# A change to a kernel

A Trainium2 kernel in raw Bass. Each change is traced through the code before it is run; then its result is given, and at the end why.

## The inputs

From the reference program:

~~~python
kernel_name = 'mk_macaron_d1_jaxref_r8_c379bd'
_drawn_inputs = setup_inputs
def setup_inputs(seed: int=0):
    np.random.seed(seed)
    _w = jnp.asarray
    def _L0_attn_setup():
        import jax, jax.numpy as jnp
        import numpy as np
        import math
        DIM = 128
        NUM_HEADS = 16
        HEAD_DIM = DIM // NUM_HEADS
        MAX_BIAS = 8.0
        SCALE = HEAD_DIM ** (-0.5)
        def _alibi_slopes(n):
            def pow2(n):
                start = 2.0 ** (-2.0 ** (-(math.log2(n) - 3)))
                return [start * start ** i for i in range(n)]
            if math.log2(n).is_integer():
                return pow2(n)
            c = 2 ** math.floor(math.log2(n))
            return pow2(c) + _alibi_slopes(2 * c)[0::2][:n - c]
        def _rotate_half(t):
            t1, t2 = jnp.split(t, 2, axis=-1)
            return jnp.concatenate([-t2, t1], axis=-1)
        key = jax.random.key(seed)
        k1, k2, k3, k4 = jax.random.split(key, 4)
        B, N, C = (2, 256, DIM)
        x = jax.random.normal(k1, (B, N, C), dtype=jnp.float32)
        qkv_w = jax.random.normal(k2, (3 * C, C), dtype=jnp.float32) * C ** (-0.5)
        proj_w = jax.random.normal(k3, (C, C), dtype=jnp.float32) * C ** (-0.5)
        proj_b = jax.random.normal(k4, (C,), dtype=jnp.float32) * 0.01
        slopes = jnp.asarray(np.array(_alibi_slopes(NUM_HEADS), dtype=np.float32))
        return {'x': x, 'qkv_w': qkv_w, 'proj_w': proj_w, 'proj_b': proj_b, 'slopes': slopes}
    _L0_attn_in = _L0_attn_setup()
    def _L0_ffn_setup():
        import jax, jax.numpy as jnp
        import numpy as np
        D = 128
        F = 352
        E = 8
        TOP_K = 2
        key = jax.random.key(seed)
        ks = jax.random.split(key, 6)
        std = 0.02
        x = jax.random.normal(ks[0], (2, 256, D), dtype=jnp.float32)
        router_w = jax.random.normal(ks[1], (D, E), dtype=jnp.float32) * std
        w1 = jax.random.normal(ks[2], (E, D, F), dtype=jnp.float32) * std
        v1 = jax.random.normal(ks[3], (E, D, F), dtype=jnp.float32) * std
        w2 = jax.random.normal(ks[4], (E, F, D), dtype=jnp.float32) * std
        bias = jnp.zeros((D,), dtype=jnp.float32)
        return {'x': x, 'router_w': router_w, 'w1': w1, 'v1': v1, 'w2': w2, 'bias': bias}
    _L0_ffn_in = _L0_ffn_setup()
    _d = {'L0_attn_x': _L0_attn_in['x'], 'L0_attn_qkv_w': _L0_attn_in['qkv_w'], 'L0_attn_proj_w': _L0_attn_in['proj_w'], 'L0_attn_proj_b': _L0_attn_in['proj_b'], 'L0_attn_slopes': _L0_attn_in['slopes'], 'L0_ffn_router_w': _L0_ffn_in['router_w'], 'L0_ffn_w1': _L0_ffn_in['w1'], 'L0_ffn_v1': _L0_ffn_in['v1'], 'L0_ffn_w2': _L0_ffn_in['w2'], 'L0_ffn_bias': _L0_ffn_in['bias']}
    _x0 = _d['L0_attn_x']
    _d['L0_attn_x'] = jax.random.normal(jax.random.fold_in(jax.random.key(seed), 1), (8, 256, 128), dtype=_x0.dtype)
    del _x0
    return _d
def setup_inputs(seed=0):
    import zlib
    import numpy as np
    out = dict(_drawn_inputs(seed))
    spreads = {'L0_ffn_bias': (0.0, 0.1)}
    factors = {'L0_attn_proj_b': 5.756,
     'L0_ffn_router_w': 8.0,
     'L0_ffn_w1': 8.0,
     'L0_ffn_v1': 8.0,
     'L0_ffn_w2': 8.0}
    for name, (base, spread) in spreads.items():
        noise = np.random.default_rng([zlib.crc32(name.encode()), seed]).standard_normal(out[name].shape)
        drawn = base * np.exp(spread * noise) if base else spread * noise
        out[name] = jnp.asarray(drawn.astype(out[name].dtype))
    for name, factor in factors.items():
        out[name] = (out[name] * factor).astype(out[name].dtype)
    return out
~~~

## The kernel

This version passes the check below. Parts that the changes do not touch are left out, as marked.

~~~python
from contextlib import ExitStack
import concourse.bass as bass
from concourse import mybir
F32 = mybir.dt.float32
F32R = mybir.dt.float32r
BF16 = mybir.dt.bfloat16
U32 = mybir.dt.uint32
I32 = mybir.dt.int32
ALU = mybir.AluOpType
ACT = mybir.ActivationFunctionType
AX = mybir.AxisListType
B, N, D = 8, 256, 128
P = 128
TB = N // P
NT = B * TB
H, HD = 16, 8
E, F = 8, 352
EPS = 1e-5
REG = B * N + 2 * P
NB = (2 * B * N + E * (P - 1)) // P
GS = 3
NG = NB // GS
SPARE = NB - 2 * B * N // P
BLOCK_ROWS = E * REG // P + SPARE
# ... lines 25 to 34 stand in the diff
CHUNKS = [(4, 4), (2, 8)]
S1_SLOTS = [2, 2, 2, 2, 2, 2, 1, 1, 1, 1, 0, 0, 0, 0, 0, 0]
S1_FIRST = [sum(S1_SLOTS[:s]) for s in range(16)]
def macaron(nc, x, small_w, w1, v1, w2, ffn_bias, proj_b, slopes, ident, dist, dist_t, rope, expert_ids,
            far, ones_rows, out):
    ctx = ExitStack()
    with ctx:
        ctx.enter_context(nc.allow_low_precision(reason="exact splits"))
        def sb(name, shape, dt=F32):
            return ctx.enter_context(nc.sbuf_tensor(name, shape, dt))
        def sem(name):
            return ctx.enter_context(nc.semaphore(name))
        def sems(name, n):
            return [ctx.enter_context(nc.semaphore(f"{name}{i}")) for i in range(n)]
        xres = sb("xres", [P, NT, D])
# ... lines 50 to 52 left out
        stage = sb("stage", [P, RING * TB * 4 * N])
        stage_up = stage[:, 0:E * 2 * F].rearrange("p (e f) -> p e f", e=E)
        dist_sb, dist_t_sb = stage[:, E * 2 * F:E * 2 * F + P], stage[:, E * 2 * F + P:E * 2 * F + 2 * P]
        far_v = stage[0:H, 0:2 * N].rearrange("p (s n) -> p s n", s=2)
# ... lines 57 to 64 stand in the diff
        idn, idn_r = sb("idn", [P, P]), sb("idn_r", [P, P], F32R)
        xbT_hi = [sb(f"xbT_hi{i}", [P, GS * P], F32R) for i in range(2)]
# ... lines 67 to 90 stand in the diff
        slope_col = sb("slope_col", [H, 1])
        ids = sb("ids", [P, TB, E])
        bst = sb("bst", [P, NT, 6])
        mv = sb("mv", [P, NT, 2])
        rstd = sb("rstd", [P, NT])
        nmr = sb("nmr", [P, NT])
        mhalf = sb("mhalf", [P, 4])
        top = sb("top", [P, NT, 8])
        ix = sb("ix", [P, 4, 8], U32)
# ... lines 100 to 108 stand in the diff
        pos = sb("pos", [P, 2, NT], U32)
        wts = [sb(f"wts{r}", [P, NT, 2]) for r in range(2)]
        ex = sb("ex", [P, NT, 8])
        sm, rs = sb("sm", [P, NT]), sb("rs", [P, NT])
        nm = sb("nm", [P, TB, H])
        rden = sb("rden", [P, 2, 4 * TB * 2, 1])
        own, own_lo = sb("own", [P, E]), sb("own_lo", [P, E])
        zoff = sb("zoff", [P, 1])
        zscrap = sb("zscrap", [P, 1])
# ... lines 118 to 128 stand in the diff
        tle = scr[0:1, 2520:2832].rearrange("p (n e) -> p n e", e=E)
# ... lines 130 to 137 stand in the diff
        psS1, psS2, psO, psD, psA = bank[0:2], bank[2:5], bank[5], bank[6], bank[7]
        xin = sems("xin", 4)
        idn_landed, trig_landed, small_landed, const_landed = (sem(n) for n in (
            "idn_landed", "trig_landed", "small_landed", "const_landed"))
# ... lines 142 to 148 stand in the diff
        LNS = ("f1", "at", "f2")
        stats_done = [sem(f"stats_done_{w}") for w in LNS]
        mean_done = [sem(f"mean_done_{w}") for w in LNS]
        rstd_done = [sem(f"rstd_done_{w}") for w in LNS]
        eps_done = [sem(f"eps_done_{w}") for w in LNS]
        nmr_done = [sem(f"nmr_done_{w}") for w in LNS]
        xn_done = [sem(f"xn_done_{w}") for w in LNS]
        xT_full = [sem(f"xT_full_{w}") for w in LNS]
# ... lines 157 to 166 stand in the diff
        comb = sems("comb", 2)
        v_full_at, v_copied, qk_full, cos_done, sin_done = (sem(n) for n in (
            "v_full_at", "v_copied", "qk_full", "cos_done", "sin_done"))
        split_step = sem("split_step")
# ... lines 171 to 189 left out
        def _(sp):
# ... lines 191 to 195 left out
            sp.dma_start(dist_t_sb, dist_t).then_inc(trig_landed, 16)
            sp.dma_start(ids[:, :, :], expert_ids).then_inc(ids_landed, 16)
            for e in range(E):
                sp.dma_start(stage_up[:, e, 0:F], w1[e]).then_inc(up_landed[e], 16)
# ... lines 200 to 209 stand in the diff
            sp.dma_start(hbias[:, :], ffn_bias.partition_broadcast(P)).then_inc(const_landed, 16)
            sp.dma_start(pbias[:, :], proj_b.partition_broadcast(P)).then_inc(const_landed, 16)
            sp.dma_start(rope_sb[:, :, :], rope).then_inc(const_landed, 16)
            def blocks(r):
# ... lines 214 to 218 left out
                else:
                    for i in range(2):
                        sp.wait_ge(scat2[i], 16 * 2 * NT // 2)
                rows = []
                for g in range(2):
                    rows += loaded(mybir.EngineType.SP, tab_r, g, BLOCK_ROWS - 1)
# ... lines 225 to 233 stand in the diff
                    if n % GS == 0 and n + XB < first + NB:
# ... lines 235 to 255 stand in the diff
                for i in range(RING):
                    sp.dma_start(ks[i][QK_ROWS:QK_ROWS + 3, :, :], d_far[:, 0]).then_inc(rows_landed, 16)
# ... lines 258 to 266 stand in the diff
                    for s, dst in ((0, q), (1, k)):
                        for t, pair in enumerate(PAIRS):
                            if pair[s] == level:
                                sp.dma_start(dst[t * HD:(t + 1) * HD, :, :], lev[:, level, s, :]
                                             ).then_inc(stack_landed[b % RING], 16)
            def max_rows(b):
# ... lines 273 to 276 left out
                sp.dma_start(q[S1_ROWS + 1:S2_ROWS, :, :], ml[:, 1, :]).then_inc(mrow_landed, 16)
            blocks(0)
            stack(0)
# ... lines 280 to 285 stand in the diff
                    max_rows(b + 1)
            blocks(1)
            for b in range(B):
                sp.wait_ge(comb[1], (b + 1) * 4)
# ... lines 290 to 292 left out
        def _(pool):
            def rstd_of(w, c, first_tile, tiles):
# ... lines 295 to 300 left out
                pool.wait_ge(rstd_done[w], c + 1)
                nc.gpsimd.tensor_tensor(nmr[:, t], nmr[:, t], rstd[:, t], ALU.mult).then_inc(nmr_done[w], 1)
# ... lines 303 to 326 stand in the diff
                nc.gpsimd.tensor_tensor(rc, rc, rsn, ALU.add).then_inc(split_step, 1)
                pool.wait_ge(split_step, b * 5 + 2)
# ... lines 329 to 364 stand in the diff
            nc.gpsimd.tensor_tensor(own[:, :], above, below, ALU.mult).then_inc(zmem, 1)
            pool.wait_ge(zmem, 5)
            nc.gpsimd.tensor_tensor(own_lo[:, :], own[:, :], raw, ALU.mult).then_inc(zmem, 1)
            nc.gpsimd.memset(ones[:, :], 1.0).then_inc(pool_const, 1)
# ... lines 369 to 379 left out
            nc.gpsimd.iota(tri8[:, :, :], [[1, E], [-1, E]], base=0, channel_multiplier=0,
                           allow_small_or_imprecise_dtypes=True).then_inc(pool_const, 1)
            nc.gpsimd.memset(mhalf[:, :], -0.5).then_inc(pool_const, 1)
            pool.wait_ge(pool_const, 12)
# ... lines 384 to 423 stand in the diff
            rstd_of(1, 2, 4, TB)
# ... lines 425 to 450 stand in the diff
            act.dma_start(wsm[:, :], small_w).then_inc(small_landed, 16)
            def ln_apply(w, c, first_tile, tiles, dst):
                act.wait_ge(nmr_done[w], c + 1)
                for t in range(first_tile, first_tile + tiles):
                    nc.scalar.activation(dst(t), xres[:, t, :], ident_f, bias=nmr[:, t:t + 1],
                                         scale=rstd[:, t:t + 1]).then_inc(xn_done[w], 1)
# ... lines 457 to 475 left out
            def blocks(r):
                first, last = r * NB, r * NB + NB
                xbT_high(first // GS)
                for n in range(first, last + 2):
                    if n < last:
# ... lines 481 to 483 left out
                        nc.scalar.activation(gel[:, n % 2, :], up_a[n % 2][:, 0:F], gelu).then_inc(gelu_done, 1)
                    if n % GS == 1 and n + 2 < last:
# ... lines 486 to 497 stand in the diff
                act.wait_ge(split_step, b * 5 + 2 * level + 1)
                if level == 0 and b:
                    act.wait_ge(stack_landed[(b - 1) % RING], ((b - 1) // RING + 1) * 16 * 2 * len(PAIRS))
# ... lines 501 to 520 left out
            def aT_copy(b):
                act.wait_ge(aT_full, b + 1)
# ... lines 523 to 529 stand in the diff
                    xT_copy(0, c - 1, xT1[(c - 1) % 2], bank[6 + (c - 1) % 2][:, :])
            up_high(0)
            act.wait_ge(idn_landed, 16)
            nc.scalar.activation(idn_r[:, :], idn[:, :], copy).then_inc(idn_r_done, 1)
# ... lines 534 to 550 left out
            for b in range(B + 1):
                for s in range(16):
# ... lines 553 to 566 left out
                    if s == 7 and b + 2 < B:
                        part(b + 2, 1)
# ... lines 569 to 575 stand in the diff
                        max_high(b + 1)
                    if s == 12 and b >= 1:
                        xT_copy(2, b - 1, xT, psA[:, 0:N])
# ... lines 579 to 584 left out
        def _(dve):
# ... lines 586 to 607 left out
            def route_pos(r, c, rank):
                T = CHUNKS[r][0]
                dve.wait_ge(rank_full[r], c + 1)
                nc.vector.tensor_tensor(base[:, 0:T, :], rank[:, 0:T, :], run[r][:, c % 2, None, :].broadcast_to([P, T, E]),
                                        ALU.add).then_inc(rt[r], 1)
                nc.vector.tensor_tensor(run[r][:, (c + 1) % 2, :], rank[:, T, :], run[r][:, c % 2, :], ALU.add).then_inc(rt[r], 1)
                dve.wait_ge(rt[r], rt_at(r, c, 2 * T + 4))
                nc.vector.tensor_tensor(sel[:, :, 0:T, :], oh[:, :, c * T:(c + 1) * T, :], base[:, None, 0:T, :].broadcast_to([P, 2, T, E]),
# ... lines 616 to 621 stand in the diff
                nc.vector.tensor_tensor(tgt, end[:, :, None].broadcast_to([P, E, 16]), thr[:, :, :], ALU.is_gt
                                        ).then_inc(tab[r], 1)
                dve.wait_ge(tab[r], 1)
                nc.vector.tensor_reduce(nb, tgt, AX.X, ALU.add).then_inc(tab[r], 1)
# ... lines 626 to 638 left out
                nc.vector.tensor_reduce(trow, tlm, AX.X, ALU.add).then_inc(tab[r], 1)
                dve.wait_ge(tab[r], 8)
                nc.vector.tensor_tensor(tab_r[:, :, 0:GS], trow.rearrange("p (g k) -> p g k", k=GS),
# ... lines 642 to 661 stand in the diff
                dve.wait_ge(zstep[r], 1)
                nc.vector.tensor_reduce(zrow[:, :], own_lo[:, :], AX.X, ALU.add).then_inc(zstep[r], 1)
                dve.wait_ge(zstep[r], 2)
# ... lines 665 to 701 left out
            def blocks(r):
                first, last = r * NB, r * NB + NB
# ... lines 704 to 720 left out
            def near_low(i, h):
                dve.wait_ge(near_hi_done, i * H + h + 1)
                nc.vector.scalar_tensor_tensor(near_lo[i][:, h, :], dist_t_sb if i else dist_sb, slope8[:, h:h + 1],
                                               near_hi[i][:, h, :].bitcast(F32), ALU.mult, ALU.subtract).then_inc(near_done, 1)
            def combine(r, b):
# ... lines 726 to 737 stand in the diff
                if b:
                    dve.wait_ge(split_step, b * 5)
                nc.vector.tensor_tensor(rc, psA[:, :].rearrange("p (s n) -> p s n", s=2),
                                        rope_sb[:, 0:1, :].broadcast_to([P, 2, N]), ALU.mult).then_inc(cos_done, 1)
                for half in range(2):
                    src, dst = slice(half * 64, half * 64 + 64), slice(64 - half * 64, 128 - half * 64)
# ... lines 744 to 779 left out
            dve.wait_ge(pool_const, 13)
            dve.wait_ge(zmem, 6)
            nc.vector.tensor_reduce(zoff[:, :], own_lo[:, :], AX.X, ALU.add).then_inc(zoff_done, 1)
# ... lines 783 to 794 stand in the diff
            blocks(0)
            def combined_stats(b):
                dve.wait_ge(comb[0], 4 * b + 4)
# ... lines 798 to 810 left out
            for b in range(B + 1):
                for s in range(16):
# ... lines 813 to 832 left out
                        route_top(1, b - 1, lg)
                    if s == 15 and b >= 1:
# ... lines 835 to 841 stand in the diff
                combine(1, b)
        @block.tensor
        def _(pe):
# ... lines 845 to 860 left out
            def blocks(r):
                experts = []
                first, last = r * NB, r * NB + NB
                def xbT(g):
                    experts.extend(loaded(mybir.EngineType.PE, tab_e, g - r * NG, E - 1))
                    for n in range(GS * g, GS * g + GS):
                        pe.wait_ge(xb_landed[n % XB], 16 * (n // XB + 1))
# ... lines 868 to 874 stand in the diff
                def up(n, dst, a, done):
                    s = slice((n % GS) * P, (n % GS + 1) * P)
                    hi, lo = xbT_hi[(n // GS) % 2][:, s], xbT_lo[(n // GS) % 2][:, s]
# ... lines 878 to 915 left out
            def ln_T(w, b, src):
                pe.wait_ge(xn_done[w], 2 * b + 2)
                for t in range(TB):
                    i = nc.tensor.transpose(psA[:, t * P:(t + 1) * P], src(t), idn[:, :])
                i.then_inc(xT_full[w], 1)
# ... lines 921 to 1003 left out
            for c in range(6):
                if c < 4:
                    if c >= 2:
# ... lines 1007 to 1013 stand in the diff
                if 1 <= c < 5:
                    logits(0, c - 1, xT1[(c - 1) % 2], bank[c - 1][:, 0:32])
# ... lines 1016 to 1027 left out
            for b in range(B + 1):
                for s in range(16):
# ... lines 1030 to 1055 left out
                        out_T(b, 0)
                    if s == 11 and b >= 1:
                        if b + 2 < B:
# ... lines 1059 to 1065 stand in the diff
                        ranks(1, b - 1, rank)
            blocks(1)
def _constants():
    import numpy as np
    ident = np.eye(P, dtype=np.float32)
    pos = np.arange(N)
# ... lines 1072 to 1082 left out
    rows = np.stack([pos >= P] * 3 + [pos < P] * 3 + [pos >= 0] * 2).astype(np.dtype("bfloat16"))
    rows = np.broadcast_to(rows[:, None, :], (8, H, N))
    return [np.ascontiguousarray(a) for a in (ident, dist, dist.T, rope, ids, far, rows)]
def kernel(L0_attn_x, L0_attn_qkv_w, L0_attn_proj_w, L0_attn_proj_b, L0_attn_slopes, L0_ffn_router_w, L0_ffn_w1,
# ... lines 1087 to 1094 left out
    ident, dist, dist_t, rope, ids, far, rows = _constants()
# ... lines 1096 to 1106 left out
~~~

## The check

Each version is built for the chip and then run in the instruction-level simulator with its race detector on. The run must end, and the outputs must be finite and agree with the reference within bounds. A version can fail by a data race, a semaphore race, a deadlock, NaN or inf, wrong values, a read of memory that it has not written, or a refusal by the build. The simulator fills memory that was never written with NaN and refuses most reads of bytes that still belong to an earlier tile.

## Change 1, to the kernel above

~~~diff
--- before.py
+++ after.py
@@ -25,10 +25,14 @@
 ZG = 8
 FCH = [(0, 128), (128, 128), (256, 96)]
 XB, YS = 6, 3
+XW = D + 1
+ZR = ZG + 1 + SPARE
+SCRAP = 2 * B * N
+YP_ROWS = SCRAP + P * ZR
 PAIRS = [(0, 0), (1, 0), (2, 0), (0, 1), (1, 1), (0, 2)]
 QK_ROWS = len(PAIRS) * HD
-S1_ROWS = 66
-S2_ROWS = 68
+S1_ROWS = QK_ROWS + 6
+S2_ROWS = S1_ROWS + 2
 VW = 32
 RING = 3
 CQ, CK, CV, CP, CR, CEND = 0, 128, 256, 384, 512, 520
@@ -57,8 +61,11 @@
         probs = stage[:, :].rearrange("p (g k h n) -> p g k h n", g=RING, k=TB, h=4)
         near_hi = [sb(f"near_hi{i}", [P, H, P], F32R) for i in range(2)]
         near_lo = [sb(f"near_lo{i}", [P, H, P], F32R) for i in range(2)]
-        qs = [sb(f"qs{i}", [P, H, N], BF16) for i in range(RING)]
-        ks = [sb(f"ks{i}", [P, H, N], BF16) for i in range(RING)]
+        qk_rows = sb("qk_rows", [P, 2 * RING, H, N], BF16)
+        qs, ks = [qk_rows[:, i] for i in range(RING)], [qk_rows[:, RING + i] for i in range(RING)]
+        qk_f = qk_rows[:, :, :, :].rearrange("p a h n -> p (a h n)").bitcast(F32)
+        xn1 = qk_f[:, 0:NT * 2 * XW].rearrange("p (t k w) -> p t k w", t=NT, k=2)
+        zero_rows1 = qk_f[:, 4608:4608 + ZR * XW].rearrange("p (z w) -> p z w", w=XW)
         ml = qs[0][96:96 + H, 0:2, :]
         vaug = sb("vaug", [P, RING, TB, H, HD + 1])
         rope_sb = sb("rope_sb", [P, 2, N])
@@ -67,24 +74,27 @@
         xbT_lo = [sb(f"xbT_lo{i}", [P, GS * P], F32R) for i in range(2)]
         lev = sb("lev", [P, 3, 2, N], BF16)
         far_l = lev[0:H]
-        xn2 = sb("xn2", [P, 2, TB, D])
-        scr = sb("scr", [P, 3328])
+        xn2 = sb("xn2", [P, 2, TB, XW])
+        scr = sb("scr", [P, 3336])
         def cut(a, n):
             return scr[:, a:a + n]
-        xn1 = cut(0, NT * D).rearrange("p (t d) -> p t d", t=NT)
         xT1 = [cut(2304 + 512 * i, 512) for i in range(2)]
-        xb = cut(0, XB * P).rearrange("p (s d) -> p s d", s=XB)
-        gel = cut(768, 2 * F).rearrange("p (s f) -> p s f", s=2)
-        hid = cut(1472, 2 * F).rearrange("p (s f) -> p s f", s=2)
-        hTs = cut(2176, 2 * 384).rearrange("p (s f) -> p s f", s=2)
-        ysb = cut(2944, YS * P).rearrange("p (s d) -> p s d", s=YS)
+        xb = cut(0, XB * XW).rearrange("p (s d) -> p s d", s=XB)
+        gel = cut(776, 2 * F).rearrange("p (s f) -> p s f", s=2)
+        hid = cut(1480, 2 * F).rearrange("p (s f) -> p s f", s=2)
+        hTs = cut(2184, 2 * 384).rearrange("p (s f) -> p s f", s=2)
+        ysb = cut(2952, YS * P).rearrange("p (s d) -> p s d", s=YS)
         rc = cut(0, 2 * N).rearrange("p (s n) -> p s n", s=2)
         rsn = cut(512, 2 * N).rearrange("p (s n) -> p s n", s=2)
         oT = cut(1024, 512)
         xT = cut(1536, N)
         att = cut(1792, N).rearrange("p (t d) -> p t d", t=TB)
         xnat = cut(2048, N).rearrange("p (t d) -> p t d", t=TB)
-        grow = cut(2304, 4 * 2 * D).rearrange("p (s k d) -> p s k d", s=4, k=2)
+        grow = cut(2304, 2 * TB * D).rearrange("p (k t d) -> p k t d", k=2, t=TB)
+        xn2_again = cut(2816, 2 * TB * XW).rearrange("p (s t w) -> p s t w", s=2, t=TB)
+        early = stage[:, 2 * N:2 * N + 3 * 2 * TB * D].rearrange("p (b k t d) -> p b k t d", b=3, k=2, t=TB)
+        late = stage[:, 0:NT * 2 * D].rearrange("p (b k t d) -> p b k t d", b=B, k=2, t=TB)
+        dest = sb("dest", [P, 2 * NB], U32)
         hbias, pbias = sb("hbias", [P, D]), sb("pbias", [P, D])
         tri, ones = sb("tri", [P, P], BF16), sb("ones", [P, P], BF16)
         slope8 = sb("slope8", [P, H])
@@ -100,9 +110,6 @@
         ixf = sb("ixf", [P, 4, 2])
         oh = sb("oh", [P, 2, NT, E], BF16)
         sel = sb("sel", [P, 2, 4, E])
-        shift = sb("shift", [P, 2, E])
-        posy = sb("posy", [P, 2, NT], U32)
-        yoff = sb("yoff", [P, 2, NT])
         ohb = [sb(f"ohb{r}", [P, CHUNKS[r][0] + 1, E], BF16) for r in range(2)]
         base = sb("base", [P, 4, E])
         run = [sb(f"run{r}", [P, 2, E]) for r in range(2)]
@@ -118,11 +125,9 @@
         zrow, zat, zend, zaway = sb("zrow", [P, 1]), sb("zat", [P, 1]), sb("zend", [P, 1]), sb("zaway", [P, 1])
         zgroup = sb("zgroup", [P, 1], U32)
         zpos = sb("zpos", [P, 2, 1], U32)
-        zeros = [qs[1][:, :, :].rearrange("p h n -> p (h n)").bitcast(F32), qs[2][:, :, :].rearrange("p h n -> p (h n)").bitcast(F32)]
+        zero_rows2 = qk_f[:, 4096:4096 + (ZG + 1) * XW].rearrange("p (z w) -> p z w", w=XW)
         thr, tri8 = sb("thr", [P, E, 16]), sb("tri8", [P, E, E])
         ig = sb("ig", [1, NB])
-        moved = [xn2[:, :, :, :].rearrange("p a t d -> p (a t d)")[:, 0:2 * NT * E].rearrange("p (k t e) -> p k t e", k=2, t=NT),
-                 cut(1472, 2 * NT * E).rearrange("p (k t e) -> p k t e", k=2, t=NT)]
         tgt = scr[:, 2304:2432].rearrange("p (e j) -> p e j", e=E)
         tsel = scr[:, 2432:2496].rearrange("p (e j) -> p e j", e=E)
         nb, m16, ends = scr[:, 2496:2504], scr[0:1, 2504:2512], scr[:, 2512:2520]
@@ -130,8 +135,8 @@
         tlm = scr[0:1, 2832:3144].rearrange("p (n e) -> p n e", e=E)
         trow = scr[0:1, 3144:3144 + NB]
         tab_e, tab_r = sb("tab_e", [1, NG, 4], I32), sb("tab_r", [1, NG, 4], I32)
-        xs = [nc.dram_tensor(f"xs{r}", (BLOCK_ROWS * P + P, D), F32, kind="Internal").ap() for r in range(2)]
-        ys = [nc.dram_tensor(f"ys{r}", (NB * P, D), F32, kind="Internal").ap() for r in range(2)]
+        xs = [nc.dram_tensor(f"xs{r}", (BLOCK_ROWS * P + P, XW), F32, kind="Internal").ap() for r in range(2)]
+        yp = [nc.dram_tensor(f"yp{r}", (YP_ROWS, D), F32, kind="Internal").ap() for r in range(2)]
         d_far = nc.dram_tensor("d_far", (3, 2, H, N), BF16, kind="Internal").ap()
         bank = [ctx.enter_context(nc.psum_tensor(f"bank{i}", [P, 512], F32)) for i in range(8)]
         up_a, up_v, psH, psX = bank[0:2], bank[2:4], bank[4:7], bank[7]
@@ -142,7 +147,7 @@
         up_landed = sems("up_landed", E)
         down_landed, far_landed, ids_landed = sem("down_landed"), sem("far_landed"), sem("ids_landed")
         wu_hi_done, wu_lo_done, idn_r_done = sem("wu_hi_done"), sem("wu_lo_done"), sem("idn_r_done")
-        tri_done, pool_const, zero_done, pv_clean = sem("tri_done"), sem("pool_const"), sem("zero_done"), sem("pv_clean")
+        tri_done, pool_const, vaug_done, pv_clean = sem("tri_done"), sem("pool_const"), sem("vaug_done"), sem("pv_clean")
         slope_done, near_hi_done, near_done, far_step = (sem(n) for n in (
             "slope_done", "near_hi_done", "near_done", "far_step"))
         far_out, rows_landed, bias_added, half_done = sem("far_out"), sem("rows_landed"), sem("bias_added"), sem("half_done")
@@ -157,10 +162,12 @@
         xT_done = [sem(f"xT_done_{w}") for w in LNS]
         lg_full, rt, rank_full, pos_done = sems("lg_full", 2), sems("rt", 2), sems("rank_full", 2), sems("pos_done", 2)
         zstep, zero_landed, zfill, zmem = sems("zstep", 2), sems("zero_landed", 2), sem("zfill"), sem("zmem")
-        zoff_done, spare_landed, ypos_done = sem("zoff_done"), sem("spare_landed"), sem("ypos_done")
+        zoff_done, spare_landed = sem("zoff_done"), sem("spare_landed")
+        numbered, again_done, numbers_at = sem("numbered"), sems("again_done", 2), sem("numbers_at")
         gate_step, gate_exp, tab = sems("gate_step", 2), sems("gate_exp", 2), sems("tab", 2)
         scat1, scat2 = sem("scat1"), sems("scat2", 2)
-        xb_landed, y_stored, g_landed = sems("xb_landed", XB), sems("y_stored", YS), sems("g_landed", 4)
+        xb_landed, y_stored, dest_done = sems("xb_landed", XB), sems("y_stored", YS), sem("dest_done")
+        early_landed, g_landed, late_landed = sems("early_landed", 3), sem("g_landed"), sems("late_landed", B)
         xbT_full, xbT_hi_done, xbT_lo_done, a_full, v_full, gelu_done, hid_done = (sem(n) for n in (
             "xbT_full", "xbT_hi_done", "xbT_lo_done", "a_full", "v_full", "gelu_done", "hid_done"))
         hT_full, hTs_done, y_full, y_copied = (sem(n) for n in ("hT_full", "hTs_done", "y_full", "y_copied"))
@@ -200,10 +207,10 @@
                 sp.dma_start(stage_up[:, e, F:2 * F], v1[e]).then_inc(up_landed[e], 16)
             for k, (f, w) in enumerate(FCH):
                 sp.dma_start(wd[0:w, :, k, :], w2[:, f:f + w, :].rearrange("e p d -> p e d")).then_inc(down_landed, 16)
-            sp.wait_ge(zmem, 1)
+            sp.wait_ge(numbered, 3)
             for r in range(2):
                 sp.dma_start(xs[r][E * REG:E * REG + SPARE * P, :].rearrange("(k p) d -> p k d", p=P),
-                             zeros[0][:, 0:SPARE * P].rearrange("p (k d) -> p k d", k=SPARE)).then_inc(spare_landed, 16)
+                             zero_rows1[:, ZG + 1:ZR, :]).then_inc(spare_landed, 16)
             sp.dma_start(dist_sb, dist).then_inc(const_landed, 16)
             sp.dma_start(slope8[:, :], slopes.partition_broadcast(P)).then_inc(const_landed, 16)
             sp.dma_start(slope_col[:, :], slopes.rearrange("(h o) -> h o", o=1)).then_inc(const_landed, 16)
@@ -225,9 +232,6 @@
                 first = r * NB
                 def load(n):
                     sp.dma_start(xb[:, n % XB, :], xs[r][bass.ds(rows[n - first] * P, P), :]).then_inc(xb_landed[n % XB], 16)
-                def store(n):
-                    sp.wait_ge(y_copied, n + 1)
-                    sp.dma_start(ys[r][(n - first) * P:(n - first + 1) * P, :], ysb[:, n % YS, :]).then_inc(y_stored[n % YS], 16)
                 for n in range(first, first + XB):
                     load(n)
                 for n in range(first, first + NB):
@@ -235,21 +239,29 @@
                         rows += loaded(mybir.EngineType.SP, tab_r, (n + XB - first) // GS, BLOCK_ROWS - 1)
                     if n + XB < first + NB:
                         sp.wait_ge(xbT_full, n // GS + 1)
+                        sp.wait_ge(dest_done, n // GS + 1)
                         load(n + XB)
-                    if n == 33:
+                    if n == 6:
+                        far_in()
+                    if n == 30:
                         far_rows()
-                    if n >= first + 3:
-                        store(n - 3)
-                for n in range(first + NB - 3, first + NB):
-                    store(n)
-            def far_rows():
+                for s in range(YS):
+                    sp.wait_ge(y_stored[s], 16 * NB // YS * (r + 1))
+                for b in range(3 if r == 0 else B):
+                    if r == 0:
+                        sp.dma_start(early[:, b], pairs(r, b)).then_inc(early_landed[b], 16)
+                    else:
+                        sp.dma_start(late[:, b], pairs(r, b)).then_inc(late_landed[b], 16)
+            def pairs(r, b):
+                return yp[r][b * 2 * N:(b + 1) * 2 * N, :].rearrange("(k t p) d -> p k t d", k=2, p=P)
+            def far_in():
                 sp.wait_ge(wu_lo_done, 1)
                 sp.dma_start(far_v, far).then_inc(far_landed, 16)
-                sp.wait_ge(zero_done, 2 * RING)
                 for i in range(RING):
                     sp.dma_start(qs[i][QK_ROWS:QK_ROWS + 3, :, :], ones_rows[0:3]).then_inc(rows_landed, 16)
                     sp.dma_start(ks[i][QK_ROWS + 3:QK_ROWS + 6, :, :], ones_rows[3:6]).then_inc(rows_landed, 16)
                     sp.dma_start(ks[i][S1_ROWS:S2_ROWS, :, :], ones_rows[6:8]).then_inc(rows_landed, 16)
+            def far_rows():
                 sp.wait_ge(far_step, 5)
                 sp.dma_start(d_far.rearrange("l s h n -> h l s n"), far_l).then_inc(far_out, 16)
                 sp.wait_ge(far_out, 16)
@@ -258,9 +270,7 @@
                     sp.dma_start(qs[i][QK_ROWS + 3:QK_ROWS + 6, :, :], d_far[:, 1]).then_inc(rows_landed, 16)
             def stack(b):
                 q, k = qs[b % RING], ks[b % RING]
-                if b < RING:
-                    sp.wait_ge(zero_done, 2 * RING)
-                else:
+                if b >= RING:
                     sp.wait_ge(s2_full, 16 * (b - RING + 1))
                 for level, made in ((0, 2), (1, 4), (2, 5)):
                     sp.wait_ge(split_step, b * 5 + made)
@@ -280,6 +290,10 @@
             stack(1)
             max_rows(0)
             for b in range(B):
+                if b + 3 < B:
+                    if b:
+                        sp.wait_ge(comb[0], 4 * (b + 3))
+                    sp.dma_start(grow, pairs(0, b + 3)).then_inc(g_landed, 16)
                 if b + 2 < B:
                     stack(b + 2)
                 if b + 1 < B:
@@ -303,24 +317,33 @@
             def scatter(r, c, src, landed):
                 tiles = CHUNKS[r][0]
                 pool.wait_ge(pos_done[r], c + 1)
+                pool.wait_ge(again_done[r], c + 1)
                 for t in range(c * tiles, (c + 1) * tiles):
                     for k in range(2):
                         nc.gpsimd.indirect_dma_start(
                             out=xs[r][:, :], out_offset=bass.IndirectOffsetOnAxis(ap=pos[:, k, t:t + 1], axis=0),
-                            in_=src(t), in_offset=None).then_inc(landed, 16)
-            def gather(r, tile):
-                n = r * NT + tile
-                if tile >= 4:
-                    pool.wait_ge(comb[r], 2 * (tile - 3))
-                for k in range(2):
-                    nc.gpsimd.indirect_dma_start(
-                        out=grow[:, n % 4, k, :], out_offset=None, in_=ys[r][:, :],
-                        in_offset=bass.IndirectOffsetOnAxis(ap=posy[:, k, tile:tile + 1], axis=0)
-                    ).then_inc(g_landed[n % 4], 16)
-            def all_stored(r):
-                pool.wait_ge(ypos_done, 5 * r + 5)
-                for s in range(YS):
-                    pool.wait_ge(y_stored[s], 16 * NB // YS * (r + 1))
+                            in_=src(t, k), in_offset=None).then_inc(landed, 16)
+            def destinations(g):
+                for n in range(GS * g, GS * g + GS):
+                    pool.wait_ge(xb_landed[n % XB], 16 * (n // XB + 1))
+                s = GS * g % XB
+                nc.gpsimd.tensor_copy(dest[:, GS * g:GS * g + GS], xb[:, s:s + GS, D].bitcast(U32)).then_inc(dest_done, 1)
+            def y_scatter(r, n):
+                pool.wait_ge(y_copied, n + 1)
+                pool.wait_ge(dest_done, n // GS + 1)
+                nc.gpsimd.indirect_dma_start(
+                    out=yp[r][:, :], out_offset=bass.IndirectOffsetOnAxis(ap=dest[:, n:n + 1], axis=0),
+                    in_=ysb[:, n % YS, :], in_offset=None).then_inc(y_stored[n % YS], 16)
+            def number_pairs(b):
+                if b >= 2:
+                    pool.wait_ge(scat2[b % 2], 64 * (b // 2))
+                for k, dst in ((0, xn2), (1, xn2_again)):
+                    nc.gpsimd.iota(dst[:, b % 2, :, D].bitcast(U32), [[P, TB]], base=b * 2 * N + k * N, channel_multiplier=1
+                                   ).then_inc(numbers_at, 1)
+            def copy_again(b):
+                pool.wait_ge(xn_done[2], 2 * b + 2)
+                nc.gpsimd.tensor_copy(xn2_again[:, b % 2, :, 0:D], xn2[:, b % 2, :, 0:D]).then_inc(again_done[1], 1)
+                pool.wait_ge(numbers_at, 2 * b + 2)
             def split_qk(b):
                 pool.wait_ge(cos_done, b + 1)
                 pool.wait_ge(sin_done, b * 2 + 2)
@@ -329,36 +352,40 @@
                 nc.gpsimd.tensor_tensor(rc, rc, lev[:, 0], ALU.subtract).then_inc(split_step, 1)
                 pool.wait_ge(split_step, b * 5 + 4)
                 nc.gpsimd.tensor_tensor(lev[:, 2], rc, lev[:, 1], ALU.subtract).then_inc(split_step, 1)
+            def zero_scatter(r):
+                zeros = zero_rows2 if r else zero_rows1
+                pool.wait_ge(zstep[r], 9)
+                pool.wait_ge(numbered, 4 if r else 3)
+                nc.gpsimd.indirect_dma_start(
+                    out=xs[r][:, :], out_offset=bass.IndirectOffsetOnAxis(ap=zpos[:, 0, :], axis=0),
+                    in_=zeros[:, ZG, :], in_offset=None).then_inc(zero_landed[r], 16)
+                nc.gpsimd.indirect_dma_start(
+                    out=xs[r].rearrange("(g z) d -> g (z d)", z=ZG),
+                    out_offset=bass.IndirectOffsetOnAxis(ap=zpos[:, 1, :], axis=0),
+                    in_=zeros[:, 0:ZG, :].rearrange("p z w -> p (z w)"), in_offset=None).then_inc(zero_landed[r], 16)
             def project_bias(b):
                 pool.wait_ge(xn_done[1], 2 * b + 2)
                 nc.gpsimd.tensor_tensor(xres[:, 2 * b:2 * b + 2, :], xres[:, 2 * b:2 * b + 2, :],
                                         pbias[:, None, :].broadcast_to([P, TB, D]), ALU.add).then_inc(pb_added, 1)
-            def add_ffn_bias(r):
-                if r == 0:
-                    nc.gpsimd.tensor_scalar(hbias[:, :], hbias[:, :], 0.5, None, ALU.mult).then_inc(half_done, 1)
-                    pool.wait_ge(half_done, 1)
-                pool.wait_ge(xn_done[2 * r], NT)
-                for q in range(4):
-                    nc.gpsimd.tensor_tensor(xres[:, 4 * q:4 * q + 4, :], xres[:, 4 * q:4 * q + 4, :],
-                                            hbias[:, None, :].broadcast_to([P, 4, D]), ALU.add).then_inc(bias_added, 1)
-            def zero_scatter(r):
-                pool.wait_ge(zstep[r], 9)
-                if r == 1:
-                    pool.wait_ge(zfill, 1)
-                nc.gpsimd.indirect_dma_start(
-                    out=xs[r][:, :], out_offset=bass.IndirectOffsetOnAxis(ap=zpos[:, 0, :], axis=0),
-                    in_=zeros[r][:, 0:D], in_offset=None).then_inc(zero_landed[r], 16)
-                nc.gpsimd.indirect_dma_start(
-                    out=xs[r].rearrange("(g z) d -> g (z d)", z=ZG),
-                    out_offset=bass.IndirectOffsetOnAxis(ap=zpos[:, 1, :], axis=0),
-                    in_=zeros[r][:, 0:ZG * D], in_offset=None).then_inc(zero_landed[r], 16)
-            nc.gpsimd.memset(zeros[0][:, 0:ZG * D], 0.0).then_inc(zmem, 1)
+            def add_ffn_bias(r, q):
+                if q == 0:
+                    if r == 0:
+                        nc.gpsimd.tensor_scalar(hbias[:, :], hbias[:, :], 0.5, None, ALU.mult).then_inc(half_done, 1)
+                        pool.wait_ge(half_done, 1)
+                    pool.wait_ge(xn_done[2 * r], NT)
+                nc.gpsimd.tensor_tensor(xres[:, 4 * q:4 * q + 4, :], xres[:, 4 * q:4 * q + 4, :],
+                                        hbias[:, None, :].broadcast_to([P, 4, D]), ALU.add).then_inc(bias_added, 1)
+            nc.gpsimd.memset(zero_rows1, 0.0).then_inc(zmem, 1)
             raw, above, below = sel[:, 0, 0, :], sel[:, 0, 1, :], sel[:, 0, 2, :]
             nc.gpsimd.iota(raw, [[-16, E]], base=0, channel_multiplier=1,
                            allow_small_or_imprecise_dtypes=True).then_inc(zmem, 1)
             nc.gpsimd.iota(zscrap[:, :], [[0, 1]], base=BLOCK_ROWS * P, channel_multiplier=1,
                            allow_small_or_imprecise_dtypes=True).then_inc(pool_const, 1)
             pool.wait_ge(zmem, 2)
+            nc.gpsimd.iota(zero_rows1[:, :, D].bitcast(U32), [[1, ZR]], base=SCRAP, channel_multiplier=ZR).then_inc(numbered, 1)
+            for t in range(TB):
+                nc.gpsimd.iota(xn1[:, t::TB, :, D].bitcast(U32), [[2 * N, B], [N, 2]], base=t * P, channel_multiplier=1
+                               ).then_inc(numbered, 1)
             nc.gpsimd.tensor_scalar(above, raw, 0.0, None, ALU.is_ge).then_inc(zmem, 1)
             nc.gpsimd.tensor_scalar(below, raw, 16.0, None, ALU.is_lt).then_inc(zmem, 1)
             pool.wait_ge(zmem, 4)
@@ -384,40 +411,37 @@
             nc.gpsimd.tensor_scalar(tri8[:, :, :], tri8[:, :, :], 0.0, None, ALU.is_ge).then_inc(pool_const, 1)
             for c in range(4):
                 rstd_of(0, c, 4 * c, 4)
+            nc.gpsimd.memset(vaug[:, :, :, :, :], 1.0).then_inc(vaug_done, 1)
+            pool.wait_ge(numbered, 3)
             for c in range(4):
-                scatter(0, c, lambda t: xn1[:, t, :], scat1)
+                scatter(0, c, lambda t, k: xn1[:, t, k, :], scat1)
             zero_scatter(0)
             pool.wait_ge(const_landed, 16 * 6)
+            pool.wait_ge(trig_landed, 16)
             nc.gpsimd.tensor_scalar(slope8[:, :], slope8[:, :], 8.0, None, ALU.mult).then_inc(slope_done, 1)
-            pool.wait_ge(slope_done, 1)
-            pool.wait_ge(trig_landed, 16)
-            for i, d in ((0, dist_sb), (1, dist_t_sb)):
-                for h in range(H):
-                    nc.gpsimd.tensor_scalar(near_hi[i][:, h, :], d, slope8[:, h:h + 1], None, ALU.mult).then_inc(near_hi_done, 1)
-            for i in range(RING):
-                if i == 1:
-                    pool.wait_ge(zero_landed[0], 32)
-                    pool.wait_ge(spare_landed, 32)
-                for rows in (qs[i], ks[i]):
-                    nc.gpsimd.memset(rows[0:96, :, :].rearrange("p h n -> p (h n)").bitcast(F32), 0.0).then_inc(zero_done, 1)
-            nc.gpsimd.memset(vaug[:, :, :, :, :], 1.0).then_inc(zero_done, 1)
-            pool.wait_ge(far_landed, 16)
-            nc.gpsimd.tensor_scalar(far_v, far_v, slope_col[:, :], 8.0, ALU.mult, ALU.mult).then_inc(far_step, 1)
-            pool.wait_ge(far_step, 1)
-            nc.gpsimd.tensor_copy(far_l[:, 0], far_v).then_inc(far_step, 1)
-            pool.wait_ge(far_step, 2)
-            nc.gpsimd.tensor_tensor(far_v, far_v, far_l[:, 0], ALU.subtract).then_inc(far_step, 1)
-            pool.wait_ge(far_step, 3)
-            nc.gpsimd.tensor_copy(far_l[:, 1], far_v).then_inc(far_step, 1)
-            pool.wait_ge(far_step, 4)
-            nc.gpsimd.tensor_tensor(far_l[:, 2], far_v, far_l[:, 1], ALU.subtract).then_inc(far_step, 1)
-            add_ffn_bias(0)
-            all_stored(0)
-            for t in range(4):
-                gather(0, t)
+            destinations(0)
+            for n in range(NB):
+                if n % GS == 0 and n + GS < NB:
+                    destinations(n // GS + 1)
+                y_scatter(0, n)
+                if n == 14:
+                    pool.wait_ge(far_landed, 16)
+                    nc.gpsimd.tensor_scalar(far_v, far_v, slope_col[:, :], 8.0, ALU.mult, ALU.mult).then_inc(far_step, 1)
+                if n == 15:
+                    pool.wait_ge(far_step, 1)
+                    nc.gpsimd.tensor_copy(far_l[:, 0], far_v).then_inc(far_step, 1)
+                if n == 16:
+                    pool.wait_ge(far_step, 2)
+                    nc.gpsimd.tensor_tensor(far_v, far_v, far_l[:, 0], ALU.subtract).then_inc(far_step, 1)
+                if n == 17:
+                    pool.wait_ge(far_step, 3)
+                    nc.gpsimd.tensor_copy(far_l[:, 1], far_v).then_inc(far_step, 1)
+                if n == 18:
+                    pool.wait_ge(far_step, 4)
+                    nc.gpsimd.tensor_tensor(far_l[:, 2], far_v, far_l[:, 1], ALU.subtract).then_inc(far_step, 1)
+                if 19 <= n < 23:
+                    add_ffn_bias(0, n - 19)
             rstd_of(1, 0, 0, TB)
-            gather(0, 4)
-            gather(0, 5)
             rstd_of(1, 1, 2, TB)
             project_bias(0)
             split_qk(0)
@@ -425,26 +449,31 @@
             project_bias(1)
             split_qk(1)
             for b in range(B + 1):
-                if b + 3 < B:
-                    gather(0, 2 * b + 6)
-                    gather(0, 2 * b + 7)
                 if b + 2 < B:
                     project_bias(b + 2)
                     split_qk(b + 2)
                 if b >= 1:
+                    number_pairs(b - 1)
                     rstd_of(2, b - 1, 2 * b - 2, TB)
                 if b + 3 < B:
                     rstd_of(1, b + 3, 2 * b + 6, TB)
                 if b == B - 2:
                     pool.wait_ge(s2_full, 16 * (B - 2))
-                    nc.gpsimd.memset(zeros[1][:, 0:ZG * D], 0.0).then_inc(zfill, 1)
+                    nc.gpsimd.memset(zero_rows2, 0.0).then_inc(zfill, 1)
+                    pool.wait_ge(zfill, 1)
+                    nc.gpsimd.iota(zero_rows2[:, :, D].bitcast(U32), [[1, ZG + 1]], base=SCRAP, channel_multiplier=ZR
+                                   ).then_inc(numbered, 1)
                 if b >= 1:
-                    scatter(1, b - 1, lambda t: xn2[:, (t // TB) % 2, t % TB, :], scat2[(b - 1) % 2])
+                    copy_again(b - 1)
+                    scatter(1, b - 1, lambda t, k: (xn2_again if k else xn2)[:, (t // TB) % 2, t % TB, :], scat2[(b - 1) % 2])
             zero_scatter(1)
-            add_ffn_bias(1)
-            all_stored(1)
-            for t in range(NT):
-                gather(1, t)
+            destinations(NG)
+            for n in range(NB, 2 * NB):
+                if n % GS == 0 and n + GS < 2 * NB:
+                    destinations(n // GS + 1)
+                y_scatter(1, n)
+                if NB + 4 <= n < NB + 8:
+                    add_ffn_bias(1, n - NB - 4)
         @block.scalar
         def _(act):
             copy, gelu, exp, ident_f = ACT.Copy, ACT.Gelu, ACT.Exp, ACT.Identity
@@ -486,12 +515,19 @@
                         xbT_high(n // GS + 1)
                     if n >= first + 2:
                         y_copy(n - 2)
+                    if 1 <= n <= 2 * H:
+                        near_high((n - 1) // H, (n - 1) % H)
+            def near_high(i, h):
+                if i == 0 and h == 0:
+                    act.wait_ge(slope_done, 1)
+                nc.scalar.activation(near_hi[i][:, h, :], dist_t_sb if i else dist_sb, ident_f, scale=slope8[:, h:h + 1]
+                                     ).then_inc(near_hi_done, 1)
             def values(b):
                 act.wait_ge(v_full_at, b + 1)
                 if b >= RING:
                     act.wait_ge(pv_full, 4 * (b - RING + 1))
                 if b == 0:
-                    act.wait_ge(zero_done, 2 * RING + 1)
+                    act.wait_ge(vaug_done, 1)
                 nc.scalar.activation(vaug[:, b % RING, :, :, 0:HD],
                                      psA[:, N:2 * N].rearrange("p (t h d) -> p t h d", t=TB, h=H), copy).then_inc(v_copied, 1)
             def part(b, level):
@@ -523,7 +559,7 @@
                 nc.scalar.activation(xT, psD[:, 0:N], copy).then_inc(aT_done, 1)
             for c in range(5):
                 if c < 4:
-                    ln_apply(0, c, 4 * c, 4, lambda t: xn1[:, t, :])
+                    ln_apply(0, c, 4 * c, 4, lambda t: xn1[:, t, 0, 0:D])
                 if c >= 1:
                     if c >= 3:
                         act.wait_ge(lg_full[0], c - 2)
@@ -569,7 +605,7 @@
                     if s == 10 and b >= 1:
                         if b >= 3:
                             act.wait_ge(scat2[(b - 1) % 2], 64 * ((b - 1) // 2))
-                        ln_apply(2, b - 1, 2 * b - 2, TB, lambda t: xn2[:, (t // TB) % 2, t % TB, :])
+                        ln_apply(2, b - 1, 2 * b - 2, TB, lambda t: xn2[:, (t // TB) % 2, t % TB, 0:D])
                     if s == 10 and b < B:
                         oT_copy(b, 0)
                     if s == 11 and b + 1 < B:
@@ -616,6 +652,9 @@
                                         ALU.mult).then_inc(rt[r], 1)
                 dve.wait_ge(rt[r], rt_at(r, c, 2 * T + 6))
                 nc.vector.tensor_reduce(pos[:, :, c * T:(c + 1) * T], sel[:, :, 0:T, :], AX.X, ALU.add).then_inc(pos_done[r], 1)
+            def copy_again(c):
+                dve.wait_ge(xn_done[0], 4 * c + 4)
+                nc.vector.tensor_copy(xn1[:, 4 * c:4 * c + 4, 1, 0:D], xn1[:, 4 * c:4 * c + 4, 0, 0:D]).then_inc(again_done[0], 1)
             def block_table(r):
                 end = run[r][:, 0, :]
                 dve.wait_ge(rt[r], rt_at(r, CHUNKS[r][1], 0))
@@ -642,20 +681,6 @@
                                         ig[:, :].rearrange("p (g k) -> p g k", k=GS), ALU.add).then_inc(tab[r], 1)
                 nc.vector.tensor_reduce(tab_e[:, :, 0:GS], tle[:, :, 0:E - 1].rearrange("p (g k) e -> p g k e", k=GS), AX.X, ALU.add
                                         ).then_inc(tab[r], 1)
-            def result_rows(r):
-                dve.wait_ge(tab[r], 10)
-                dve.wait_ge(pos_done[r], CHUNKS[r][1])
-                nc.vector.tensor_tensor(shift[:, 0, :], ends, nb, ALU.subtract).then_inc(ypos_done, 1)
-                dve.wait_ge(ypos_done, 5 * r + 1)
-                nc.vector.scalar_tensor_tensor(shift[:, 1, :], shift[:, 0, :], float(P), thr[:, :, 0], ALU.mult, ALU.subtract
-                                               ).then_inc(ypos_done, 1)
-                dve.wait_ge(ypos_done, 5 * r + 2)
-                nc.vector.tensor_tensor(moved[r], oh[:, :, :, :], shift[:, 1, None, None, :].broadcast_to([P, 2, NT, E]),
-                                        ALU.mult).then_inc(ypos_done, 1)
-                dve.wait_ge(ypos_done, 5 * r + 3)
-                nc.vector.tensor_reduce(yoff[:, :, :], moved[r], AX.X, ALU.add).then_inc(ypos_done, 1)
-                dve.wait_ge(ypos_done, 5 * r + 4)
-                nc.vector.tensor_tensor(posy[:, :, :], yoff[:, :, :], pos[:, :, :], ALU.add).then_inc(ypos_done, 1)
             def zero_rows(r):
                 dve.wait_ge(rt[r], rt_at(r, CHUNKS[r][1], 0))
                 nc.vector.tensor_tensor(own_lo[:, :], own[:, :], run[r][:, 0, :], ALU.mult).then_inc(zstep[r], 1)
@@ -726,12 +751,20 @@
                 if b == 0:
                     dve.wait_ge(gate_step[r], 4)
                     dve.wait_ge(bias_added, 4 * r + 4)
-                for t in range(2 * b, 2 * b + 2):
-                    dve.wait_ge(g_landed[t % 4], 32 * ((r * NT + t) // 4 + 1))
-                    for k in range(2):
+                if r == 1:
+                    dve.wait_ge(late_landed[b], 16)
+                    rows = late[:, b]
+                elif b < 3:
+                    dve.wait_ge(early_landed[b], 16)
+                    rows = early[:, b]
+                else:
+                    dve.wait_ge(g_landed, 16 * (b - 2))
+                    rows = grow
+                for k in range(2):
+                    for t in range(2 * b, 2 * b + 2):
                         if k:
-                            dve.wait_ge(comb[r], 2 * t + 1)
-                        nc.vector.scalar_tensor_tensor(xres[:, t, :], grow[:, t % 4, k, :], wts[r][:, t, k:k + 1], xres[:, t, :],
+                            dve.wait_ge(comb[r], 4 * b + t % 2 + 1)
+                        nc.vector.scalar_tensor_tensor(xres[:, t, :], rows[:, k, t % 2, :], wts[r][:, t, k:k + 1], xres[:, t, :],
                                                        ALU.mult, ALU.add).then_inc(comb[r], 1)
             def rotate(b):
                 dve.wait_ge(qk_full, b + 1)
@@ -783,12 +816,12 @@
             dve.wait_ge(zoff_done, 1)
             for c in range(4):
                 route_top(0, c, bank[c][:, 0:32])
+                copy_again(c)
                 if c == 1:
                     up_low(0)
                 route_pos(0, c, bank[c][:, 64:104].rearrange("p (t e) -> p t e", e=E))
             block_table(0)
             zero_rows(0)
-            result_rows(0)
             gates(0, 0)
             for e in range(1, E):
                 up_low(e)
@@ -835,7 +868,6 @@
                         route_pos(1, b - 1, rank)
             block_table(1)
             zero_rows(1)
-            result_rows(1)
             gates(1, 0)
             blocks(1)
             for b in range(B):
@@ -868,7 +900,7 @@
                     if g:
                         pe.wait_ge(xbT_lo_done, g)
                     for k in range(GS):
-                        i = nc.tensor.transpose(psX[:, k * P:(k + 1) * P], xb[:, (GS * g + k) % XB, :], idn[:, :])
+                        i = nc.tensor.transpose(psX[:, k * P:(k + 1) * P], xb[:, (GS * g + k) % XB, 0:D], idn[:, :])
                     i.then_inc(xbT_full, 1)
                 def moving(n, a):
                     return wu[:, bass.ds(experts[n - first], 1), a:a + F].rearrange("p o f -> p (o f)")
@@ -1007,7 +1039,7 @@
                         pe.wait_ge(xT_done[0], c - 1)
                     pe.wait_ge(xn_done[0], 4 * c + 4)
                     for t in range(4):
-                        i = nc.tensor.transpose(bank[6 + c % 2][:, t * P:(t + 1) * P], xn1[:, 4 * c + t, :], idn[:, :])
+                        i = nc.tensor.transpose(bank[6 + c % 2][:, t * P:(t + 1) * P], xn1[:, 4 * c + t, 0, 0:D], idn[:, :])
                     i.then_inc(xT_full[0], 1)
                 if c == 1:
                     pe.wait_ge(small_landed, 16)
@@ -1059,7 +1091,7 @@
                             pe.wait_ge(sin_done, 2 * b + 6)
                         if b >= 2:
                             pe.wait_ge(rt[1], rt_at(1, b - 1, 0))
-                        ln_T(2, b - 1, lambda t: xn2[:, (b - 1) % 2, t, :])
+                        ln_T(2, b - 1, lambda t: xn2[:, (b - 1) % 2, t, 0:D])
                     if s == 13 and b >= 1:
                         logits(1, b - 1, xT, lg)
                     if s == 15 and b >= 1:
~~~

### Trace

1. The diff in order.
- Constants: `XW = D + 1` = 129, `SPARE` = 39 − 32 = 7, `ZR` = 16, `SCRAP` = 4096, `YP_ROWS` = 6144; `S1_ROWS` 66 → 54, `S2_ROWS` 68 → 56.
- `qk_rows` joins `qs` and `ks`; `xn1`, `zero_rows1`, `zero_rows2` become F32 views of it.
- `scr` grows to 3336; `xb` widens; `gel`, `hid`, `hTs`, `ysb` shift; `grow` shrinks; `xn2_again` at 2816, `early` and `late` on `stage`, new `dest`.
- `shift`, `posy`, `yoff`, `moved` and `result_rows` go.
- DRAM: `xs` rows get a 129th word; `yp` replaces `ys`.
- Semaphores: `vaug_done`, `numbered`, `again_done`, `numbers_at`, `dest_done`, `early_landed`, `late_landed`; `zero_done`, `ypos_done` go.
- SP: stores go, `pairs` loads and `far_in` come. Pool: `destinations`, `y_scatter`, `number_pairs`, `copy_again`; the zero memsets and gathers go. ACT: `near_high`. DVE: `copy_again(c)`, `combine`. PE: slices `0:D`.

2. Are the views in bounds? `qk_rows` holds 6·16·256 = 24576 bf16, or 12288 F32. `xn1` is 16·2·129 = 4128, ending below 4608. `zero_rows1` is 4608..6672. `zero_rows2` is 4096..5257, inside `qs[2]` (4096..6144). In `scr`: `xb` 0..774, `gel` 776..1480, `hid` ..2184, `hTs` ..2952, `ysb` ..3336. `grow` is 2304..2816 and `xn2_again` is 2816..3332. All fit, and growth in SBUF is small.

3. Are rows 0..55 of `qs` and `ks` written now that the memsets are gone? `stack` writes 48 rows. `far_in` writes q 48:51, k 51:54 and k 54:56; `far_rows` writes k 48:51 and q 51:54; `max_rows` writes q 55 in its printed line, q 54 lying in the omitted lines. No row from 56 up is needed if the omitted matmuls slice by `S1_ROWS` and `S2_ROWS`; those lines are left out.

4. Does `far_in` overwrite `xn1` while it is being scattered? It runs at n = 6, after `sp.wait_ge(xbT_full, n // GS + 1)` = 3. PE transposes blocks only after its earlier `xn1` transposes. The waits on `scat1`, `zero_landed` and `spare_landed` at the head of SP's `blocks` are in omitted lines, so nothing is held against this spot.

5. Do the destination numbers survive? `iota` writes 32-bit integers in word D, DMAs move them without a cast, and `destinations` copies U32 to U32. For pair (k, t, p) the number is b·512 + k·256 + t%2·128 + p, which `pairs` reads back as `(k t p)`. Zero rows carry 4096 + 16p + z, at most 6143 < `YP_ROWS`. They match.

6. Does the new pipeline deadlock? Pool runs `destinations(0)`, then at n = 0 `destinations(1)`, which needs blocks 3..5, loaded up front. At n = 3 it needs 6..8; SP loads them at n = 0..2 after `dest_done` ≥ 1. At n = 36 the bound `n + GS < NB` stops it. Round 1 starts with `destinations(13)`, where s = 39 % 6 = 3, and SP's first loads there are n = 39..44 on slots 3,4,5,0,1,2. Each of the three `ysb` slots gets 13 increments of 16, as `16 * NB // YS` expects. No cycle appears.

7. `near_high` runs for n = 1..32 in round 0 and never in round 1, where n ≥ 39. Its scale is a [P, 1] operand, legal on ScalarE. `slope_done` follows `const_landed` 96 and `trig_landed` 16, so `slope8`, `dist_sb` and `dist_t_sb` are present.

8. Now `xn2_again`, F32 columns 2816..3332 of `scr`. Slot 0 is 2816..3074 and slot 1 is 3074..3332; in slot 1, t = 0 is 3074..3203. Which other users of `scr` are live during round 1's scatters? The table scratch did not move: `tle` 2520..2832, `tlm` 2832..3144, `trow` 3144..3183, all on partition 0. Question: can `block_table(1)` write these while a scatter still reads `xn2_again`?

9. Pool's last scatter is `scatter(1, 7, …)`, at b = 8. Its waits are `pool.wait_ge(pos_done[r], c + 1)` = 8 and `again_done[1]` ≥ 8. For k = 1 the source is `xn2_again[:, (t // TB) % 2, t % TB, :]`; t = 14 gives slot 1, tile 0, columns 3074..3203 on all partitions, and each DMA signals `scat2[1]` when done.

10. DVE increments `pos_done[1]` to 8 in `route_pos(1, 7, rank)` at b = 8, s = 15. The loop then ends and the next printed line is `block_table(1)`. Its first wait is `rt[r]`, which DVE itself feeds through `route_pos`; then come waits on `tab[r]`, met by its own steps. The printed `nc.vector.tensor_reduce(trow, tlm, …)` writes columns 3144..3183 of partition 0, inside the source of the t = 14 DMA. Thus the scatter may start only once `pos_done` is 8, exactly when DVE is free to go on to the table.

11. Could something order them? A wait on `scat2[1]` before the `trow` write would do it. SP's `scat2` wait is in its own `blocks(1)` and holds SP only. ACT's `scat2` wait concerns slots of earlier batches. Lines 626 to 638 are omitted and unchanged. In the earlier kernel this scratch overlapped `grow`, whose round-0 gathers had been consumed by DVE's own `combine`, and the scatter source was `xn2` outside `scr`, so that code had no cause to wait on `scat2`. Nothing printed supplies the order.

12. Pool's write has the same gap: `copy_again(7)` writes slot 1, while DVE's road to the table goes through `xn2`, transposes, logits and ranks, never `again_done[1]`. The Trainium skill's overview says engines run in parallel and synchronise only through semaphores, and its DMA page makes the completion semaphore the sign that a transfer is finished. So the `trow` write races with both the copy and the DMA read.

13. Remaining places. `grow` against `tgt`: DVE consumed `grow` itself and waited for those reads on `comb[0]` in `combined_stats` before the table, which closes it. `number_pairs(0)` against round 0's `ysb`: SP waits all `y_stored` before the `early` loads, and later chains pass through `combine`. `early` (columns 512..2048 of `stage`) lies in probability slot 0; the ordering of the first exponentials against `combine(0, 2)` is in omitted lines, so no finding.

14. Weighing: the overlap of `xn2_again` with `tlm`/`trow` is unordered on every schedule, since no semaphore links the two. If the table write wins, token data or numbers on partition 0 are also spoiled, but the race detector meets the conflict first. The forecast is a data race in `scr` at the start of the second routing table.

Verdict before the run: it fails with a data race (chance of passing: 7 in 100).

### Result

The version failed with a data race.

~~~text
RaceCondition: Single-core race (core 0)
WRITE(scr) without proper synchronization with prior op READ(scr) that updates scat20 to 224, but this WRITE only waited on scat20 >= 192. The prior op is SDMA packets on SWDGE queue 0 (qPoolDynamic) engines 0,1,2,3,4,5,6,7,8,9,10,11,12,13,14,15 (#98 on engine 0).
Prior Instruction I-1977 :  PL DMACopy out=[dt.float32@xs1_set:[[129, 19456], [1, 129]]] in=[dt.float32@scr_set+2816:[[3336, 128], [1, 129]], dt.uint32@pos_set+28:[[32, 128], [1, 1]], R[Pool_last_index_1975]] queue=qPoolDynamic mode=Copy oob_is_err=True cce_op=AluOpType.bypass single_packet=False ant_dge_precooked=False  update:S[scat20]+=16
Current Instruction I-4827 : DVE TensorTensor wait:S[tab1]>=5 out=[dt.float32@scr_set+2520:[[3336, 1], [1, 312]]] in=[dt.float32@scr_set+2512:[[3336, 1], [0, 39], [1, 8]], dt.float32@ig_set:[[39, 1], [1, 39], [0, 8]]] op=AluOpType.is_le  update:S[tab1]++1
~~~

## Trying a fix

Steps 8 and 11 found this fault; the message meets it at `tle` (2520..2832) against `xn2_again` slot 0 (from 2816), read by batch 6's `t = 12`, `k = 1` DMA. That raises `scat20` to 224; 192 was waited. DVE must wait for 256 on both `scat2` semaphores before the table.

~~~diff
--- before.py
+++ after.py
@@ -867,4 +867,6 @@
                     if s == 15 and b >= 1:
                         route_pos(1, b - 1, rank)
+            for i in range(2):
+                dve.wait_ge(scat2[i], 16 * 2 * NT // 2)
             block_table(1)
             zero_rows(1)
~~~

Each `scat2` semaphore gets 4 batches of 64, so 256 covers every round-1 scatter and, behind them, Pool's last copy and numbering. `tle`, `tlm` and `trow` then follow all of them. Pool's last scatters need only `pos_done`, already raised, and Pool's own steps, so no cycle forms. The main risk is a second fault in the zero scatter, second block loop or `late` loads, which the first run never reached; the code shows none. Chance of passing: 85 in 100.

The patched version passed the check.

The run confirms the cause in the simulator, not on a chip. The wait cures the overlap, but it also holds the table's first steps, in 2304..2520, which touch no `xn2_again`; that concurrency is given up. Not "every round-1 scatter" is covered: `zero_scatter(1)` signals `zero_landed[1]`, harmless since its source lies outside `scr`. Pool's own steps before the last scatters include `copy_again(7)`, which waits on `xn_done[2]`; ACT has already raised it, so the patch forms no cycle there.

## Why change 1 failed

The deciding rule is on the Trainium skill's DMA page: only the full completion count means that a transfer is done. Before the change the source of round 1's scatters, `xn2`, lay outside `scr`, and DVE itself had read round 0's `grow` there, so the table needed no wait on `scat2`. A chip could thus scatter table values as token features, depending on timing (not run).

The trace in hindsight. In `xn2_again`, `number_pairs(7)` writes only word D of each tile of slot 1, columns 3202 and 3331, which lie past the end of `trow` at 3183, so it does not meet the table scratch; `copy_again(7)` does. Steps 8 to 11 decided it and hold. The reported pair is a neighbour of the traced one: step 8 listed both `tle` and slot 0 but did not intersect them, so the trace followed `trow` against t = 14 on `scat2[1]`, whereas the detector met t = 12 on `scat2[0]` first. Step 11 leaned on left-out lines 626 to 638; the result confirms that they hold no sufficient `scat2` wait before `tle`. Steps 3, 4 and 13 left doubts to omitted lines; the pass of the patched version clears them for the simulator only. The conflict in step 12 with the write of `copy_again(7)` to slot 1 is closed as well: Pool waits for that copy (`again_done[1]` ≥ 8) before it issues the batch 7 scatters, whose completion the patched version awaits.

To carry over. When a new DMA source is placed over shared scratch, intersect its range with every view of that scratch, and check that each later compute write to an overlapping range is ordered, directly or through another engine's wait, after the DMA's completion, not only after the data's other consumers.
